# A change to a kernel

A Trainium2 kernel in raw Bass for eight cores. Each change is traced through the code before it is run; then its result is given, and at the end why.

## The inputs

From the reference program:

~~~python
kernel_name = 'mk_sandwich_d1_jaxref_2048_734a41'
def setup_inputs(seed: int = 0):
    np.random.seed(seed)
    _w = jnp.asarray
    def _L0_attn_setup():
        import jax, jax.numpy as jnp
        import numpy as np
        B, S, D, H = (2, 2048, 2048, 16)
        HD = D // H
        key = jax.random.key(seed)
        ks = jax.random.split(key, 5)
        scale = 0.02
        return {'hidden_states': jax.random.normal(ks[0], (B, S, D), dtype=jnp.float32), 'Wqkv_w': jax.random.normal(ks[1], (3 * D, D), dtype=jnp.float32) * scale, 'Wqkv_b': jax.random.normal(ks[2], (3 * D,), dtype=jnp.float32) * scale, 'out_w': jax.random.normal(ks[3], (D, D), dtype=jnp.float32) * scale, 'out_b': jax.random.normal(ks[4], (D,), dtype=jnp.float32) * scale}
    _L0_attn_in = _L0_attn_setup()
    def _L0_ffn_setup():
        import jax, jax.numpy as jnp
        import numpy as np
        LHS_BITS = 8
        RHS_BITS = 8
        def fake_quant(x, bits, axes):
            qmax = 2.0 ** (bits - 1) - 1.0
            amax = jnp.max(jnp.abs(x), axis=axes, keepdims=True)
            scale = jnp.where(amax > 0, amax / qmax, jnp.ones_like(amax))
            q = jnp.clip(jnp.round(x / scale), -qmax, qmax) * scale
            return x + jax.lax.stop_gradient(q - x)
        key = jax.random.key(seed)
        k1, k2, k3 = jax.random.split(key, 3)
        B, S, D, F = (4, 2048, 2048, 2048)
        x = jax.random.normal(k1, (B, S, D), dtype=jnp.float32)
        kernel = jax.random.normal(k2, (D, F), dtype=jnp.float32) * (1.0 / np.sqrt(D))
        bias = jax.random.normal(k3, (F,), dtype=jnp.float32) * 0.02
        return {'x': x, 'kernel': kernel, 'bias': bias}
    _L0_ffn_in = _L0_ffn_setup()
    _d = {
        "L0_attn_hidden_states": _L0_attn_in["hidden_states"],
        "L0_attn_Wqkv_w": _L0_attn_in["Wqkv_w"],
        "L0_attn_Wqkv_b": _L0_attn_in["Wqkv_b"],
        "L0_attn_out_w": _L0_attn_in["out_w"],
        "L0_attn_out_b": _L0_attn_in["out_b"],
        "L0_ffn_kernel": _L0_ffn_in["kernel"],
        "L0_ffn_bias": _L0_ffn_in["bias"],
    }
    _x0 = _d["L0_attn_hidden_states"]
    _d["L0_attn_hidden_states"] = jax.random.normal(jax.random.fold_in(jax.random.key(seed), 1), (4, 4096, 2048), dtype=_x0.dtype)
    del _x0
    return _d
~~~

## The kernel

This version passes the check below.

~~~python
import numpy as np
from contextlib import ExitStack
import concourse.bass as bass
import concourse.mybir as mybir
from concourse.bass_utils import run_bass_kernel_spmd
F32 = mybir.dt.float32
BF16 = mybir.dt.bfloat16
I32 = mybir.dt.int32
AF = mybir.ActivationFunctionType
OP = mybir.AluOpType
AX = mybir.AxisListType.X
B, S, D, H, HD = 4, 4096, 2048, 16, 128
TA, TO = 4096, 2048
DC = 16
SMS = 0.08838834764831845
NCORE = 8
def v_group(t, vg):
    if vg >= 2:
        return 256 + 32 * (vg - 2) + t
    if t >= 16:
        return 224 + 16 * vg + t - 16
    return 4 * vg + t if t < 4 else 2 * t + vg
def v_count(n):
    return n if n < 32 else n - 192
Q0, K0 = 32, 96
G_CHUNKS = [3, 3, 3, 3, 2, 3, 3, 3, 3, 3, 3]
G_FIRST = [sum(G_CHUNKS[:g]) for g in range(11)]
NG = 11
DEN_G = 4
NT = 64
HEADROOM = 60.0
ROUND = 12582912.0
def build_program():
    nc = bass.Bass("TRN2", target_bir_lowering=False)
    x_in = nc.dram_tensor("x", [TA, D], F32, kind="ExternalInput").ap()
    wqk = nc.dram_tensor("wqk", [128, 32 * 2048], F32, kind="ExternalInput").ap()
    wv_d = nc.dram_tensor("wv", [128, 4 * 8192], F32, kind="ExternalInput").ap()
    wo_d = nc.dram_tensor("wo", [128, 16 * 2048], F32, kind="ExternalInput").ap()
    kern_d = nc.dram_tensor("kern", [128, 16 * 2048], F32, kind="ExternalInput").ap()
    kernT_d = nc.dram_tensor("kernT", [128, 16 * 2048], F32, kind="ExternalInput").ap()
    bqkv_d = nc.dram_tensor("bqkv", [128, 48], F32, kind="ExternalInput").ap()
    bvrow_d = nc.dram_tensor("bvrow", [1, 2048], F32, kind="ExternalInput").ap()
    obrow_d = nc.dram_tensor("obrow", [1, 2048], F32, kind="ExternalInput").ap()
    fbrow_d = nc.dram_tensor("fbrow", [1, 2048], F32, kind="ExternalInput").ap()
    out_d = nc.dram_tensor("out", [TO, D], F32, kind="ExternalOutput").ap()
    khh = nc.dram_tensor("khh", [H, 128, TA], BF16, kind="Internal").ap()
    vhh = nc.dram_tensor("vhh", [32, 128, 2048], BF16, kind="Internal").ap()
    qhh = nc.dram_tensor("qhh", [H, 128, TO], BF16, kind="Internal").ap()
    ctxh = nc.dram_tensor("ctxh", [H, 128, TO], BF16, kind="Internal").ap()
    sksh = nc.dram_tensor("sksh", [2048], F32, kind="Internal").ap()
    skrh = nc.dram_tensor("skrh", [2048], F32, kind="Internal").ap()
    nqh = nc.dram_tensor("nqh", [H, TO], BF16, kind="Internal").ap()
    mkh = nc.dram_tensor("mkh", [4, 32], F32, kind="Internal").ap()
    nch = nc.dram_tensor("nch", [H, TO], BF16, kind="Internal").ap()
    bqh = nc.dram_tensor("bqh", [1, 2048], BF16, kind="Internal").ap()
    ctx = ExitStack()
    E = ctx.enter_context
    def sem(name):
        return E(nc.semaphore(name))
    def pair(name):
        return [sem(name + "0"), sem(name + "1")]
    stage_end = sem("stage_end")
    bias_ld, fb_ld = sem("bias_ld"), sem("fb_ld")
    kt_ld, kt_max = pair("kt_ld"), sem("kt_max")
    skale_ok, skale_st = sem("skale_ok"), sem("skale_st")
    const_ok, fbias_ok, fbias_st = sem("const_ok"), sem("fbias_ok"), sem("fbias_st")
    x_ld = pair("x_ld")
    ln1_v, ln1_s, ident_ok = sem("ln1_v"), sem("ln1_s"), sem("ident_ok")
    h1t_mm, h1t_ev = sem("h1t_mm"), sem("h1t_ev")
    w_ld = pair("w_ld")
    wv0_ld = [sem("wv0_ld%d" % i) for i in range(4)]
    wv_ld = [None, sem("wv1_ld"), sem("wv2_ld"), sem("wv3_ld")]
    bv_ld = sem("bv_ld")
    proj_mm, proj_ev = sem("proj_mm"), sem("proj_ev")
    qk_st = [sem("qk_st%d" % i) for i in range(4)]
    v_st = pair("v_st")
    sq_ok, nrm_mm, nrm_ev = sem("sq_ok"), sem("nrm_mm"), sem("nrm_ev")
    nq_st, kmax_ok, mk_st, bnd_ld = pair("nq_st"), sem("kmax_ok"), sem("mk_st"), sem("bnd_ld")
    bnd_v, bnd_s, shift_ok, shift_st = sem("bnd_v"), sem("bnd_s"), sem("shift_ok"), sem("shift_st")
    sk_ld = sem("sk_ld")
    k_ld, v_ld, q_ld = pair("k_ld"), pair("v_ld"), pair("q_ld")
    kern_ld, kern_q = sem("kern_ld"), sem("kern_q")
    s_mm, p_exp, pv_mm, ctx_ev = sem("s_mm"), sem("p_exp"), sem("pv_mm"), sem("ctx_ev")
    acc_ok, den_ok, den_mm, den_ev = sem("acc_ok"), sem("den_ok"), sem("den_mm"), sem("den_ev")
    ctx_st = [sem("ctx_st%d" % i) for i in range(4)]
    wo_ld = [sem("wo_ld%d" % i) for i in range(4)]
    ob_ld, bq_ld, ct_ld = sem("ob_ld"), sem("bq_ld"), pair("ct_ld")
    xr_ld = [sem("xr_ld%d" % i) for i in range(4)]
    out_mm, ffn_mm, xqt_mm, xqt_ev = sem("out_mm"), sem("ffn_mm"), sem("xqt_mm"), sem("xqt_ev")
    var_ok, rstd_ok, nm_ok, t_ok = sem("var_ok"), sem("rstd_ok"), sem("nm_ok"), sem("t_ok")
    m3_ok, c_ok, inv_ok, cs_ok, q_ok = sem("m3_ok"), sem("c_ok"), sem("inv_ok"), sem("cs_ok"), sem("q_ok")
    z_ev, zs_ok, zr_ok, ab_ok, u_ok = sem("z_ev"), sem("zs_ok"), sem("zr_ok"), sem("ab_ok"), sem("u_ok")
    out_ok, out_st = sem("out_ok"), pair("out_st")
    ones_f = E(nc.sbuf_tensor("ones_f", [1, 128], F32))
    ones_rbf = E(nc.sbuf_tensor("ones_rbf", [1, 128], BF16))
    epsv = E(nc.sbuf_tensor("epsv", [128, 1], F32))
    bqkv = E(nc.sbuf_tensor("bqkv_sb", [128, 48], F32))
    smal = E(nc.sbuf_tensor("smal", [128, 16], F32))
    sm1 = E(nc.sbuf_tensor("sm1", [1, 16], F32))
    skT = E(nc.sbuf_tensor("skT", [128, 16], F32))
    skpT = E(nc.sbuf_tensor("skpT", [128, 16], F32))
    skrT = E(nc.sbuf_tensor("skrT", [128, 16], F32))
    onesm = E(nc.sbuf_tensor("onesm", [128, 128], BF16))
    ident = E(nc.sbuf_tensor("ident", [128, 128], BF16))
    st1 = ExitStack()
    A1 = st1.enter_context
    h1fm = A1(nc.sbuf_tensor("h1fm", [128, 16 * 4096], BF16))
    wvb = [A1(nc.sbuf_tensor("wvb0", [128, 8192], BF16)), A1(nc.sbuf_tensor("wvb1", [128, 8192], BF16))]
    wfc = [A1(nc.sbuf_tensor("wfc0", [128, 2048], BF16)), A1(nc.sbuf_tensor("wfc1", [128, 2048], BF16))]
    bvB = A1(nc.sbuf_tensor("bvB", [128, 2048], BF16))
    qk = [A1(nc.sbuf_tensor("qk%d" % i, [128, 512], BF16)) for i in range(4)]
    sq = [A1(nc.sbuf_tensor("sq%d" % i, [128, 512], BF16)) for i in range(4)]
    vst = [A1(nc.sbuf_tensor("vst0", [128, 512], BF16)), A1(nc.sbuf_tensor("vst1", [128, 512], BF16))]
    nqrow = [A1(nc.sbuf_tensor("nqrow0", [128, 512], BF16)), A1(nc.sbuf_tensor("nqrow1", [128, 512], BF16))]
    nk2 = A1(nc.sbuf_tensor("nk2", [128, 32], F32))
    bn1 = A1(nc.sbuf_tensor("bn1", [128, 24], F32))
    mv1 = [A1(nc.sbuf_tensor("mv10", [128, 2], F32)), A1(nc.sbuf_tensor("mv11", [128, 2], F32))]
    nm1 = [A1(nc.sbuf_tensor("nm10", [128, 1], F32)), A1(nc.sbuf_tensor("nm11", [128, 1], F32))]
    rs1 = [A1(nc.sbuf_tensor("rs10", [128, 2], F32)), A1(nc.sbuf_tensor("rs11", [128, 2], F32))]
    st1x = ExitStack()
    xst = [st1x.enter_context(nc.sbuf_tensor("xst0", [128, 2048], F32)),
           st1x.enter_context(nc.sbuf_tensor("xst1", [128, 2048], F32))]
    h1t = st1x.enter_context(nc.sbuf_tensor("h1t", [128, 2048], BF16))
    st1x.close()
    ktst = [A1(nc.sbuf_tensor("ktst0", [128, 2048], F32)), A1(nc.sbuf_tensor("ktst1", [128, 2048], F32))]
    fb_row, bq_row = ktst[0][0:1, :], ktst[1][0:1, 0:1024].bitcast(BF16)
    kmax = A1(nc.sbuf_tensor("kmax", [128, 9], F32))
    bndq = A1(nc.sbuf_tensor("bndq", [128, 256], BF16))
    bnd = A1(nc.sbuf_tensor("bnd", [128, 256], F32))
    shift = A1(nc.sbuf_tensor("shift", [128, 256], BF16))
    st1.close()
    ps3 = ExitStack()
    psS = [ps3.enter_context(nc.psum_tensor("psS0", [128, 1536], F32)),
           ps3.enter_context(nc.psum_tensor("psS1", [128, 1536], F32))]
    psO = [ps3.enter_context(nc.psum_tensor("psO0", [128, 512], F32)),
           ps3.enter_context(nc.psum_tensor("psO1", [128, 512], F32))]
    ps3.close()
    ps1 = ExitStack()
    psT = ps1.enter_context(nc.psum_tensor("psT", [128, 2048], BF16))
    psN = [ps1.enter_context(nc.psum_tensor("psN0", [128, 512], F32)),
           ps1.enter_context(nc.psum_tensor("psN1", [128, 512], F32))]
    ps1.close()
    psY = E(nc.psum_tensor("psY", [128, 2048], F32))
    ps4 = ExitStack()
    psQ = ps4.enter_context(nc.psum_tensor("psQ", [128, 2048], BF16))
    ps4.close()
    psF = E(nc.psum_tensor("psF", [128, 2048], F32))
    psB = [psF[:, k * 512:(k + 1) * 512] for k in range(4)]
    st3a = ExitStack()
    kq = st3a.enter_context(nc.sbuf_tensor("kq", [128, 16 * 2048], BF16))
    wob3 = st3a.enter_context(nc.sbuf_tensor("wob3", [128, 8192], BF16))
    ctxt0 = st3a.enter_context(nc.sbuf_tensor("ctxt0", [128, 2048], BF16))
    st3 = ExitStack()
    A3 = st3.enter_context
    Kh = [A3(nc.sbuf_tensor("Kh0", [128, 4096], BF16))]
    Vh = [A3(nc.sbuf_tensor("Vh0", [128, 4096], BF16))]
    Qh = [A3(nc.sbuf_tensor("Qh0", [128, 2048], BF16))]
    negc = [A3(nc.sbuf_tensor("negc0", [128, 2048], BF16))]
    SKb = A3(nc.sbuf_tensor("SKb", [128, 2048], F32))
    RSKb = A3(nc.sbuf_tensor("RSKb", [128, 2048], F32))
    kst = A3(nc.sbuf_tensor("kst0", [128, 2048], F32))
    Kh.append(A3(nc.sbuf_tensor("Kh1", [128, 4096], BF16)))
    Vh.append(A3(nc.sbuf_tensor("Vh1", [128, 4096], BF16)))
    Qh.append(A3(nc.sbuf_tensor("Qh1", [128, 2048], BF16)))
    negc.append(A3(nc.sbuf_tensor("negc1", [128, 2048], BF16)))
    P = [A3(nc.sbuf_tensor("P%d" % i, [128, 3072 if i < 5 else 1536], BF16)) for i in range(6)]
    acc = A3(nc.sbuf_tensor("acc", [128, 3072], BF16))
    acc2 = A3(nc.sbuf_tensor("acc2", [128, 1536], BF16))
    acc3 = A3(nc.sbuf_tensor("acc3", [128, 512], BF16))
    accb = A3(nc.sbuf_tensor("accb", [128, 512], BF16))
    ctxst = [A3(nc.sbuf_tensor("ctxst0", [128, 512], BF16)), A3(nc.sbuf_tensor("ctxst1", [128, 512], BF16))]
    rden = A3(nc.sbuf_tensor("rden", [128, 512], F32))
    st3.close()
    st4 = ExitStack()
    A4 = st4.enter_context
    wob = [A4(nc.sbuf_tensor("wob%d" % i, [128, 8192], BF16)) for i in range(3)] + [wob3]
    ctxt = [ctxt0, A4(nc.sbuf_tensor("ctxt1", [128, 2048], BF16))]
    xt = [A4(nc.sbuf_tensor("xt%d" % i, [128, 2048], BF16)) for i in range(4)]
    xc = A4(nc.sbuf_tensor("xc", [128, 2048], F32))
    xq = A4(nc.sbuf_tensor("xq", [128, 2048], BF16))
    xqT = A4(nc.sbuf_tensor("xqT", [128, 2048], BF16))
    zt = [A4(nc.sbuf_tensor("zt0", [128, 2048], F32)), A4(nc.sbuf_tensor("zt1", [128, 2048], F32))]
    zq = A4(nc.sbuf_tensor("zq", [128, 2048], BF16))
    bqB = A4(nc.sbuf_tensor("bqB", [128, 2048], BF16))
    obr = A4(nc.sbuf_tensor("obr", [128, 512], BF16))
    bnO = A4(nc.sbuf_tensor("bnO", [128, 24], F32))
    bnX = A4(nc.sbuf_tensor("bnX", [128, 24], F32))
    bnZ = A4(nc.sbuf_tensor("bnZ", [128, 24], F32))
    mvO = A4(nc.sbuf_tensor("mvO", [128, 2], F32))
    mvX = A4(nc.sbuf_tensor("mvX", [128, 2], F32))
    mvZ = A4(nc.sbuf_tensor("mvZ", [128, 2], F32))
    var2 = A4(nc.sbuf_tensor("var2", [128, 2], F32))
    rstd2 = A4(nc.sbuf_tensor("rstd2", [128, 2], F32))
    nm = A4(nc.sbuf_tensor("nm", [128, 1], F32))
    m3 = A4(nc.sbuf_tensor("m3", [128, 1], F32))
    r3 = A4(nc.sbuf_tensor("r3", [128, 2], F32))
    amax = A4(nc.sbuf_tensor("amax", [128, 2], F32))
    sx = [A4(nc.sbuf_tensor("sx0", [128, 1], F32)), A4(nc.sbuf_tensor("sx1", [128, 1], F32))]
    zmax = A4(nc.sbuf_tensor("zmax", [128, 8], F32))
    za = A4(nc.sbuf_tensor("za", [128, 1], F32))
    zb = A4(nc.sbuf_tensor("zb", [128, 1], F32))
    st4.close()
    st3a.close()
    def sync_program(e):
        def load_ctx(i):
            e.dma_start(ctxt[i % 2][:].rearrange("p (h t) -> p h t", h=H),
                        ctxh[:, :, i * 128:(i + 1) * 128].transpose([1, 0, 2])).then_inc(ct_ld[i % 2], 16)
        def store_out(j):
            e.wait_ge(out_ok, j + 1)
            e.dma_start(out_d[j * 128:(j + 1) * 128, :], zt[j % 2][:]).then_inc(out_st[j % 2], 16)
        def load_x(i):
            if i >= 2:
                e.wait_ge(ln1_s, i - 1)
            e.dma_start(xst[i % 2][:], x_in[i * 128:(i + 1) * 128, :]).then_inc(x_ld[i % 2], 16)
        def store_v(t, vg):
            m = v_count(v_group(t, vg))
            e.wait_ge(proj_ev, v_group(t, vg) + 1)
            e.dma_start(vhh[t][:, vg * 512:(vg + 1) * 512], vst[m % 2][:]).then_inc(v_st[m % 2], 16)
        def store_norms(head):
            e.wait_ge(nrm_ev, head + 1)
            e.dma_start(nqh[head:head + 1, :].rearrange("o (r f) -> (o r) f", r=4),
                        nqrow[head % 2][0:128:32, :]).then_inc(nq_st[head % 2], 16)
        load_x(0)
        load_x(1)
        e.dma_start(bqkv[:], bqkv_d[:]).then_inc(bias_ld, 16)
        for k in range(4):
            e.wait_ge(wv0_ld[k], 16)
        load_x(2)
        load_x(3)
        e.wait_ge(wv_ld[1], 16)
        load_x(4)
        for t in range(4):
            store_v(t, 0)
        load_x(5)
        for t in range(4):
            store_v(t, 1)
        for t in range(4, 16):
            if t + 2 < 16:
                load_x(t + 2)
            store_v(t, 0)
            store_v(t, 1)
        load_x(16)
        load_x(17)
        for fc in range(16):
            for tt in range(4):
                n = Q0 + 4 * fc + tt
                e.wait_ge(proj_ev, n + 1)
                e.dma_start(qhh[fc, :, tt * 512:(tt + 1) * 512], qk[n % 4][:]).then_inc(qk_st[n % 4], 16)
            if fc + 18 < 32:
                load_x(fc + 18)
            if fc >= 1:
                store_norms(fc - 1)
        for fc in range(16):
            if fc == 0:
                e.wait_ge(ln1_s, 32)
            if fc >= 2:
                e.wait_ge(kt_max, fc - 1)
            e.dma_start(ktst[fc % 2][:], kernT_d[:, fc * 2048:(fc + 1) * 2048]).then_inc(kt_ld[fc % 2], 16)
            for tt in range(8):
                n = K0 + 8 * fc + tt
                e.wait_ge(proj_ev, n + 1)
                e.dma_start(khh[fc, :, tt * 512:(tt + 1) * 512], qk[n % 4][:]).then_inc(qk_st[n % 4], 16)
            if fc == 0:
                store_norms(15)
        e.wait_ge(kt_max, 16)
        e.dma_start(fb_row, fbrow_d[:]).then_inc(fb_ld, 16)
        e.wait_ge(skale_ok, 1)
        e.dma_start(sksh.rearrange("(c p) -> p c", p=128), skpT[:],
                    allow_slow_non_contiguous=True).then_inc(skale_st, 16)
        e.dma_start(skrh.rearrange("(c p) -> p c", p=128), skrT[:],
                    allow_slow_non_contiguous=True).then_inc(skale_st, 16)
        e.wait_ge(kmax_ok, 1)
        e.dma_start(mkh[:], nk2[0:128:32, :]).then_inc(mk_st, 16)
        e.wait_ge(nq_st[0], 128)
        e.wait_ge(nq_st[1], 128)
        e.dma_start(bndq[:], nqh.rearrange("h (b f) -> (h b) f", b=8)).then_inc(bnd_ld, 16)
        e.wait_ge(mk_st, 16)
        for head in range(H):
            e.dma_start(kmax[head * 8:(head + 1) * 8, 0:8].rearrange("p (r c) -> p r c", r=4),
                        mkh[:, 2 * head:2 * head + 2].partition_broadcast(8),
                        allow_slow_non_contiguous=True).then_inc(bnd_ld, 16)
        for t in range(16, 32):
            store_v(t, 0)
        e.wait_ge(fbias_ok, 1)
        e.dma_start(bqh[:], bq_row).then_inc(fbias_st, 16)
        e.wait_ge(shift_ok, 1)
        e.dma_start(nch.rearrange("h (b f) -> (h b) f", b=8), shift[:]).then_inc(shift_st, 16)
        for t in range(16, 32):
            store_v(t, 1)
        for vg in (2, 3):
            for t in range(32):
                store_v(t, vg)
        for k in range(4):
            e.wait_ge(qk_st[k], 16 * 48)
        e.wait_ge(v_st[0], 16 * 64)
        e.wait_ge(v_st[1], 16 * 64)
        e.wait_ge(skale_st, 32)
        e.wait_ge(fbias_st, 16)
        e.wait_ge(shift_st, 16)
        e.drain().then_inc(stage_end, 1)
        e.wait_ge(stage_end, 5)
        def load_head(h):
            p = h % 2
            if h >= 2:
                e.wait_ge(pv_mm, 4 * NG * (h - 1))
            e.dma_start(Kh[p][:], khh[h][:, :]).then_inc(k_ld[p], 16)
            e.dma_start(Vh[p][:], vhh[:, :, h * 128:(h + 1) * 128].transpose([1, 0, 2])).then_inc(v_ld[p], 16)
            e.dma_start(Qh[p][:], qhh[h][:, :]).then_inc(q_ld[p], 16)
            e.dma_start(negc[p][0:96:32, :], nch[h:h + 1, :].broadcast_to([3, TO])).then_inc(q_ld[p], 16)
        load_head(0)
        e.dma_start(SKb[:], sksh.rearrange("(o f) -> o f", o=1).broadcast_to([128, 2048])).then_inc(sk_ld, 16)
        e.dma_start(RSKb[:], skrh.rearrange("(o f) -> o f", o=1).broadcast_to([128, 2048])).then_inc(sk_ld, 16)
        for t in range(NT):
            h, qt = t // 4, t % 4
            if t % 3 == 0 and t < 48:
                if t >= 3:
                    e.wait_ge(kern_q, t // 3)
                e.dma_start(kst[:], kern_d[:, t // 3 * 2048:(t // 3 + 1) * 2048]).then_inc(kern_ld, 16)
            if qt == 0 and h + 1 < H:
                load_head(h + 1)
            e.wait_ge(ctx_ev, t + 1)
            e.dma_start(ctxh[h, :, qt * 512:(qt + 1) * 512], ctxst[t % 2][:]).then_inc(ctx_st[qt], 16)
            if t == 60:
                e.wait_ge(ctx_st[0], 256)
                load_ctx(0)
        e.wait_ge(stage_end, 8)
        e.dma_start(bqB[:], bqh.broadcast_to([128, 2048])).then_inc(bq_ld, 16)
        for i in range(1, 16):
            if i % 4 == 0:
                e.wait_ge(ctx_st[i // 4], 256)
            if i >= 2:
                e.wait_ge(out_mm, 4 * (i - 1))
            load_ctx(i)
            if i >= 4:
                store_out(i - 4)
        for i in range(12, 16):
            store_out(i)
        e.wait_ge(out_st[0], 128)
        e.wait_ge(out_st[1], 128)
    def gpsimd_program(e):
        e.memset(ident[:], 1.0)
        e.drain()
        e.affine_select(ident[:], ident[:], [[-1, 128]], OP.is_equal, 0.0, base=0,
                        channel_multiplier=1).then_inc(ident_ok, 1)
        for k in range(4):
            e.dma_start(wvb[0][:, k * 2048:(k + 1) * 2048], wv_d[:, k * 2048:(k + 1) * 2048]).then_inc(wv0_ld[k], 16)
        e.dma_start(bvB[:], bvrow_d[:].broadcast_to([128, 2048])).then_inc(bv_ld, 16)
        e.wait_ge(x_ld[1], 32)
        e.dma_start(wvb[1][:], wv_d[:, 8192:16384]).then_inc(wv_ld[1], 16)
        e.wait_ge(x_ld[0], 16 * 7)
        for fc in range(32):
            if fc >= 2:
                e.wait_ge(proj_mm, Q0 + 4 * (fc - 1) if fc <= 17 else K0 + 8 * (fc - 17))
            e.dma_start(wfc[fc % 2][:], wqk[:, fc * 2048:(fc + 1) * 2048]).then_inc(w_ld[fc % 2], 16)
        e.wait_ge(proj_mm, v_group(31, 0) + 1)
        e.dma_start(wvb[0][:], wv_d[:, 2 * 8192:3 * 8192]).then_inc(wv_ld[2], 16)
        e.wait_ge(proj_mm, v_group(31, 1) + 1)
        e.dma_start(wvb[1][:], wv_d[:, 3 * 8192:]).then_inc(wv_ld[3], 16)
        e.drain().then_inc(stage_end, 1)
        e.wait_ge(stage_end, 5)
        wo_v = wo_d.rearrange("p (dc f) -> p dc f", dc=16)
        def load_wo(fg):
            e.dma_start(wob[fg][:].rearrange("p (dc f) -> p dc f", dc=16),
                        wo_v[:, :, fg * 512:(fg + 1) * 512]).then_inc(wo_ld[fg], 16)
        load_wo(3)
        e.wait_ge(pv_mm, 4 * NG * 15)
        e.wait_ge(kern_q, 16)
        load_wo(0)
        load_wo(1)
        load_wo(2)
        e.wait_ge(stage_end, 8)
        e.dma_start(obr[0:128:32, :], obrow_d.rearrange("o (r f) -> (o r) f", r=4)).then_inc(ob_ld, 16)
        for i in range(16):
            if i >= 4:
                e.wait_ge(out_ok, i - 3)
            e.dma_start(xt[i % 4][:], x_in[i * 128:(i + 1) * 128, :]).then_inc(xr_ld[i % 4], 16)
    def tensor_program(e):
        def turn(i):
            e.wait_ge(ln1_s, i + 1)
            if i >= 1:
                e.wait_ge(h1t_ev, i)
            for dc in range(DC):
                tr = e.transpose(psT[:, dc * 128:(dc + 1) * 128], h1t[:, dc * 128:(dc + 1) * 128], ident[:])
            tr.then_inc(h1t_mm, 1)
        def project_v(t, vg):
            n = v_group(t, vg)
            e.wait_ge(h1t_ev, t + 1)
            if n >= 4:
                e.wait_ge(proj_ev, n - 3)
            for dc in range(DC):
                if n == 0 and dc % 4 == 0:
                    e.wait_ge(wv0_ld[dc // 4], 16)
                mm = e.matmul(psB[n % 4], h1fm[:, dc * 4096 + t * 128:dc * 4096 + (t + 1) * 128],
                              wvb[vg % 2][:, dc * 512:(dc + 1) * 512], start=(dc == 0), stop=(dc == DC - 1))
            mm.then_inc(proj_mm, 1)
        def project_qk(n, fc, tt):
            e.wait_ge(proj_ev, n - 3)
            for dc in range(DC):
                mm = e.matmul(psB[n % 4], wfc[fc % 2][:, dc * 128:(dc + 1) * 128],
                              h1fm[:, dc * 4096 + tt * 512:dc * 4096 + (tt + 1) * 512],
                              start=(dc == 0), stop=(dc == DC - 1))
            mm.then_inc(proj_mm, 1)
        def norms(u):
            e.wait_ge(sq_ok, u + 1)
            if u >= 2:
                e.wait_ge(nrm_ev, u - 1)
            for k in range(4):
                mm = e.matmul(psN[u % 2][32 * k:32 * k + 32, :], onesm[:, 0:32], sq[k][:],
                              start=True, stop=True, tile_position=(0, 32 * k), skip_group_check=True)
            mm.then_inc(nrm_mm, 1)
        e.wait_ge(ident_ok, 1)
        turn(0)
        for t in range(4):
            if t < 3:
                turn(t + 1)
            project_v(t, 0)
        e.wait_ge(wv_ld[1], 16)
        for t in range(4):
            if t == 2:
                turn(4)
            project_v(t, 1)
        for t in range(4, 16):
            if t < 15:
                turn(t + 1)
            project_v(t, 0)
            project_v(t, 1)
        for fc in range(16):
            e.wait_ge(w_ld[fc % 2], 16 * (fc // 2 + 1))
            for tt in range(4):
                project_qk(Q0 + 4 * fc + tt, fc, tt)
            turn(16 + fc)
            if fc >= 1:
                norms(fc - 1)
        for fc in range(16):
            e.wait_ge(w_ld[fc % 2], 16 * (8 + fc // 2 + 1))
            if fc == 0:
                e.wait_ge(h1t_ev, 32)
            for half in range(2):
                for tt in range(4 * half, 4 * half + 4):
                    project_qk(K0 + 8 * fc + tt, fc, tt)
                norms(15 + 2 * fc + half)
        for t in range(16, 32):
            project_v(t, 0)
            if t == 16:
                norms(47)
        for t in range(16, 32):
            project_v(t, 1)
        for vg in (2, 3):
            e.wait_ge(wv_ld[vg], 16)
            for t in range(32):
                project_v(t, vg)
        e.drain().then_inc(stage_end, 1)
        e.wait_ge(stage_end, 5)
        def values(n):
            t, g = n // NG, n % NG
            h = t // 4
            if g == 0:
                if t >= 2:
                    e.wait_ge(ctx_ev, t - 1)
                if t % 4 == 0:
                    e.wait_ge(v_ld[h % 2], 16 * (h // 2 + 1))
            for j in range(G_CHUNKS[g]):
                kc = G_FIRST[g] + j
                col = j * 512 + (G_CHUNKS[g - 1] * 512 if g % 2 else 0)
                mm = e.matmul(psO[t % 2][:], Vh[h % 2][:, kc * 128:(kc + 1) * 128], P[g // 2][:, col:col + 512],
                              start=(kc == 0), stop=(kc == 31), skip_group_check=True)
            mm.then_inc(pv_mm, 1)
        n = 0
        for t in range(NT):
            h, qt = t // 4, t % 4
            p = h % 2
            if qt == 0:
                e.wait_ge(k_ld[p], 16 * (h // 2 + 1))
                e.wait_ge(q_ld[p], 32 * (h // 2 + 1))
            for g in range(NG):
                if n >= 2:
                    e.wait_ge(p_exp, n - 1)
                if t >= 1 and g == DEN_G:
                    e.wait_ge(den_ok, t)
                    e.matmul(psS[n % 2][:, 1024:1536], onesm[:], accb[:], start=True, stop=True).then_inc(den_mm, 1)
                if t >= 1 and g == DEN_G + 2:
                    e.wait_ge(den_ev, t)
                for j in range(G_CHUNKS[g]):
                    r = 32 * j
                    e.matmul(psS[n % 2][:, j * 512:(j + 1) * 512], onesm[r:r + 1, :],
                             negc[p][r:r + 1, qt * 512:(qt + 1) * 512], start=True, stop=False)
                for j in range(G_CHUNKS[g]):
                    kc = G_FIRST[g] + j
                    mm = e.matmul(psS[n % 2][:, j * 512:(j + 1) * 512], Kh[p][:, kc * 128:(kc + 1) * 128],
                                  Qh[p][:, qt * 512:(qt + 1) * 512], start=False, stop=True)
                mm.then_inc(s_mm, 1)
                if n >= 2:
                    values(n - 2)
                n += 1
        e.wait_ge(p_exp, n)
        values(n - 2)
        values(n - 1)
        e.wait_ge(den_ok, NT)
        e.matmul(psS[0][:, 1024:1536], onesm[:], accb[:], start=True, stop=True).then_inc(den_mm, 1)
        e.drain().then_inc(stage_end, 1)
        e.wait_ge(stage_end, 8)
        e.wait_ge(ob_ld, 16)
        for i in range(18):
            if i < 16:
                e.wait_ge(ct_ld[i % 2], 16 * (i // 2 + 1))
                if i >= 1:
                    e.wait_ge(t_ok, i)
                for fg in range(4):
                    r = 32 * fg
                    e.matmul(psY[:, fg * 512:(fg + 1) * 512], onesm[r:r + 1, :], obr[r:r + 1, :],
                             start=True, stop=False, tile_position=(r, 0))
                for fg in range(4):
                    e.wait_ge(wo_ld[fg], 16)
                    for dc in range(DC):
                        mm = e.matmul(psY[:, fg * 512:(fg + 1) * 512], ctxt[i % 2][:, dc * 128:(dc + 1) * 128],
                                      wob[fg][:, dc * 512:(dc + 1) * 512], start=False, stop=(dc == DC - 1))
                    mm.then_inc(out_mm, 1)
            if i >= 2:
                j = i - 2
                e.wait_ge(xqt_ev, 2 * (j + 1))
                for fg in range(4):
                    if j >= 1:
                        e.wait_ge(z_ev, 4 * (j - 1) + fg + 1)
                    for dc in range(DC):
                        mm = e.matmul(psF[:, fg * 512:(fg + 1) * 512], xqT[:, dc * 128:(dc + 1) * 128],
                                      kq[:, dc * 2048 + fg * 512:dc * 2048 + (fg + 1) * 512],
                                      start=(dc == 0), stop=(dc == DC - 1))
                    mm.then_inc(ffn_mm, 1)
            if 1 <= i <= 16:
                e.wait_ge(q_ok, i)
                if i >= 2:
                    e.wait_ge(z_ev, 4 * (i - 2) + 2)
                for dc in range(DC):
                    tr = e.transpose(psQ[:, dc * 128:(dc + 1) * 128], xq[:, dc * 128:(dc + 1) * 128], ident[:])
                    if dc % 8 == 7:
                        tr.then_inc(xqt_mm, 1)
    def vector_program(v):
        v.memset(ones_f[:], 1.0)
        v.memset(ones_rbf[:], 1.0)
        v.memset(epsv[:], 1e-5)
        v.memset(smal[:], 0.0)
        v.memset(onesm[:], 1.0)
        v.memset(sm1[:], 0.0).then_inc(const_ok, 1)
        def layer_norm(i):
            v.wait_ge(x_ld[i % 2], 16 * (i // 2 + 1))
            if i >= 2:
                v.wait_ge(ln1_s, i - 1)
            for c in range(4):
                v.bn_stats(bn1[:, c * 6:(c + 1) * 6], xst[i % 2][:, c * 512:(c + 1) * 512])
            v.drain()
            v.bn_aggr(mv1[i % 2][:], bn1[:])
            v.drain()
            v.tensor_scalar_mul(nm1[i % 2][:], mv1[i % 2][:, 0:1], -1.0).then_inc(ln1_v, 1)
            v.drain()
        def evict_v(t, vg):
            n = v_group(t, vg)
            m = v_count(n)
            if m >= 2:
                v.wait_ge(v_st[m % 2], 16 * (m // 2))
            v.wait_ge(proj_mm, n + 1)
            v.tensor_add(vst[m % 2][:], psB[n % 4], bvB[:, vg * 512:(vg + 1) * 512]).then_inc(proj_ev, 1)
        def evict_qk(n, fc):
            if n >= Q0 + 4:
                v.wait_ge(qk_st[n % 4], 16 * ((n - Q0) // 4))
            v.wait_ge(proj_mm, n + 1)
            if n % 4 == 0:
                v.drain()
            v.tensor_scalar(qk[n % 4][:], psB[n % 4], bqkv[:, fc:fc + 1], None, OP.add).then_inc(proj_ev, 1)
        def squares(u):
            if u >= 1:
                v.wait_ge(nrm_mm, u)
            v.drain()
            for k in range(4):
                sqr = v.tensor_mul(sq[k][:], qk[k][:], qk[k][:])
            sqr.then_inc(sq_ok, 1)
        def keep_norms(u):
            v.wait_ge(nrm_mm, u + 1)
            if u < 16:
                if u >= 2:
                    v.wait_ge(nq_st[u % 2], 16 * (u // 2))
                v.tensor_copy(nqrow[u % 2][:], psN[u % 2][:]).then_inc(nrm_ev, 1)
            else:
                v.reduce_max(nk2[:, u - 16:u - 15], psN[u % 2][:], axis=AX).then_inc(nrm_ev, 1)
        layer_norm(0)
        layer_norm(1)
        layer_norm(2)
        v.wait_ge(bv_ld, 16)
        for t in range(4):
            if t == 0:
                layer_norm(3)
            evict_v(t, 0)
            if t == 2:
                layer_norm(4)
        for t in range(4):
            if t == 2:
                layer_norm(5)
            evict_v(t, 1)
        for t in range(4, 16):
            if t + 2 < 16:
                layer_norm(t + 2)
            evict_v(t, 0)
            evict_v(t, 1)
        v.wait_ge(bias_ld, 16)
        for fc in range(16):
            layer_norm(16 + fc)
            for tt in range(4):
                evict_qk(Q0 + 4 * fc + tt, fc)
            squares(fc)
            if fc >= 1:
                keep_norms(fc - 1)
        for fc in range(16):
            for half in range(2):
                u = 16 + 2 * fc + half
                for tt in range(4 * half, 4 * half + 4):
                    evict_qk(K0 + 8 * fc + tt, 16 + fc)
                squares(u)
                keep_norms(u - 1)
            v.wait_ge(kt_ld[fc % 2], 16 * (fc // 2 + 1))
            v.reduce_max(skT[:, fc:fc + 1], ktst[fc % 2][:], axis=AX,
                         apply_absolute_value=True).then_inc(kt_max, 1)
        v.drain()
        v.tensor_scalar_max(skT[:], skT[:], 1e-30)
        v.drain()
        v.reciprocal(skrT[:], skT[:])
        v.drain()
        v.tensor_scalar_mul(skrT[:], skrT[:], 127.0)
        v.tensor_scalar_mul(skpT[:], skT[:], 1.0 / 127.0).then_inc(skale_ok, 1)
        evict_v(16, 0)
        keep_norms(47)
        v.drain().then_inc(kmax_ok, 1)
        evict_v(17, 0)
        v.wait_ge(fb_ld, 16)
        v.reduce_max(sm1[0:1, 0:1], fb_row, axis=AX, apply_absolute_value=True)
        v.drain()
        v.tensor_scalar(sm1[0:1, 1:2], sm1[0:1, 0:1], 1.0 / 127.0, 1e-30, OP.mult, OP.max)
        v.drain()
        v.reciprocal(sm1[0:1, 2:3], sm1[0:1, 1:2])
        v.drain()
        v.tensor_scalar(fb_row, fb_row, sm1[0:1, 2:3], None, OP.mult)
        evict_v(18, 0)
        v.drain()
        v.tensor_scalar(fb_row, fb_row, ROUND, ROUND, OP.add, OP.subtract)
        v.drain()
        v.tensor_scalar(bq_row, fb_row, sm1[0:1, 1:2], None, OP.mult).then_inc(fbias_ok, 1)
        for t in range(19, 32):
            evict_v(t, 0)
            if t == 24:
                v.wait_ge(bnd_ld, 16 * 17)
                v.reduce_max(kmax[:, 8:9], kmax[:, 0:8], axis=AX)
                v.drain()
                v.tensor_scalar(bnd[:], bndq[:], kmax[:, 8:9], 1e-12, OP.mult, OP.max).then_inc(bnd_v, 1)
            if t == 28:
                v.wait_ge(bnd_s, 1)
                v.tensor_scalar(shift[:], bnd[:], -1.01, HEADROOM / SMS, OP.mult, OP.add).then_inc(shift_ok, 1)
        for t in range(16, 32):
            evict_v(t, 1)
        for vg in (2, 3):
            for t in range(32):
                evict_v(t, vg)
        v.drain().then_inc(stage_end, 1)
        v.wait_ge(stage_end, 5)
        v.wait_ge(sk_ld, 32)
        def quant_kernel(h, step):
            if step == 0:
                v.wait_ge(kern_ld, 16 * (h + 1))
                v.tensor_mul(kst[:], kst[:], RSKb[:])
                v.drain()
            elif step == 1:
                v.tensor_scalar(kst[:], kst[:], ROUND, ROUND, OP.add, OP.subtract)
                v.drain()
            elif step == 2:
                v.tensor_mul(kq[:, h * 2048:(h + 1) * 2048], kst[:], SKb[:]).then_inc(kern_q, 1)
        def normalise_context(t, slot):
            h, qt = t // 4, t % 4
            v.wait_ge(den_mm, t + 1)
            v.drain()
            v.tensor_copy(rden[:], psS[slot][:, 1024:1536]).then_inc(den_ev, 1)
            v.drain()
            v.reciprocal(rden[:], rden[:])
            v.wait_ge(pv_mm, NG * (t + 1))
            if t >= 2:
                v.wait_ge(ctx_st[(t - 2) % 4], 16 * ((t - 2) // 4 + 1))
            v.drain()
            v.tensor_mul(ctxst[t % 2][:], psO[t % 2][:], rden[:]).then_inc(ctx_ev, 1)
        for t in range(NT):
            n = t * NG
            if t >= 1:
                normalise_context(t - 1, (n + DEN_G) % 2)
            v.wait_ge(p_exp, n + 4)
            v.tensor_add(acc[:], P[0][:], P[1][:]).then_inc(acc_ok, 1)
            if t < 48:
                quant_kernel(t // 3, t % 3)
            v.wait_ge(p_exp, n + 6)
            v.drain()
            v.tensor_add(acc[:, 0:2560], acc[:, 0:2560], P[2][:, 0:2560]).then_inc(acc_ok, 1)
            v.wait_ge(p_exp, n + 8)
            v.drain()
            v.tensor_add(acc[:], acc[:], P[3][:]).then_inc(acc_ok, 1)
            v.wait_ge(p_exp, n + 10)
            v.drain()
            v.tensor_add(acc[:], acc[:], P[4][:]).then_inc(acc_ok, 1)
            v.drain()
            v.tensor_add(acc2[:], acc[:, 0:1536], acc[:, 1536:3072])
            v.wait_ge(p_exp, n + 11)
            v.drain()
            v.tensor_add(acc2[:], acc2[:], P[5][:]).then_inc(acc_ok, 1)
            v.drain()
            v.tensor_add(acc3[:], acc2[:, 0:512], acc2[:, 512:1024])
            v.drain()
            v.tensor_add(accb[:], acc3[:], acc2[:, 1024:1536]).then_inc(den_ok, 1)
        normalise_context(NT - 1, 0)
        v.drain().then_inc(stage_end, 1)
        v.wait_ge(stage_end, 8)
        v.memset(var2[:], 1.0)
        v.wait_ge(bq_ld, 16)
        def stats(into, of, c):
            return v.bn_stats(into[:, c * 6:(c + 1) * 6], of[:, c * 512:(c + 1) * 512])
        def project_stats(i, c):
            if i < 16:
                v.wait_ge(out_mm, 4 * i + c + 1)
                stats(bnO, psY, c)
        def relu_scale(j):
            v.drain()
            v.reduce_max(zmax[:, 4:5], zmax[:, 0:4], axis=AX)
            v.drain()
            v.tensor_scalar(zmax[:, 5:6], zmax[:, 4:5], 1.0 / 127.0, 1e-30, OP.mult, OP.max)
            v.drain()
            v.reciprocal(zmax[:, 6:7], zmax[:, 5:6]).then_inc(zs_ok, 1)
        def input_scale(j):
            v.wait_ge(c_ok, j + 1)
            v.reduce_max(amax[:, 0:1], xc[:], axis=AX, apply_absolute_value=True)
            v.drain()
            v.tensor_scalar(amax[:, 0:1], amax[:, 0:1], 1.0 / 127.0, 1e-30, OP.mult, OP.max)
            v.drain()
            v.reciprocal(amax[:, 1:2], amax[:, 0:1]).then_inc(inv_ok, 1)
            v.tensor_mul(sx[j % 2][:], amax[:, 0:1], r3[:, 1:2])
        def round_input(j):
            v.wait_ge(cs_ok, j + 1)
            if j >= 1:
                v.wait_ge(xqt_mm, 2 * j)
            v.tensor_scalar(xq[:], xc[:], ROUND, ROUND, OP.add, OP.subtract).then_inc(q_ok, 1)
        def round_output(j):
            v.wait_ge(zr_ok, j + 1)
            v.tensor_scalar(zq[:], zt[j % 2][:], ROUND, ROUND, OP.add, OP.subtract)
            v.drain()
            for c in range(4):
                stats(bnZ, zq, c)
        def variances(i):
            v.drain()
            if i < 16:
                v.bn_aggr(mvO[:], bnO[:])
            if i >= 3:
                v.bn_aggr(mvZ[:], bnZ[:])
            v.drain()
            if i < 16:
                v.tensor_copy(var2[:, 0:1], mvO[:, 1:2])
            if i >= 3:
                v.tensor_scalar(var2[:, 1:2], mvZ[:, 1:2], zmax[:, 5:6], zmax[:, 5:6], OP.mult, OP.mult)
            v.drain().then_inc(var_ok, 1)
        def evict_ffn(j, c):
            if 0 <= j < 16:
                z = zt[j % 2][:, c * 512:(c + 1) * 512]
                if j >= 2 and c == 0:
                    v.wait_ge(out_st[j % 2], 16 * (j // 2))
                v.wait_ge(ffn_mm, 4 * j + c + 1)
                v.scalar_tensor_tensor(z, psF[:, c * 512:(c + 1) * 512], sx[j % 2][:, 0:1],
                                       bqB[:, c * 512:(c + 1) * 512], OP.mult, OP.add).then_inc(z_ev, 1)
                v.drain()
                v.reduce_max(zmax[:, c:c + 1], z, axis=AX)
        for i in range(19):
            j = i - 3
            project_stats(i, 0)
            if j >= 0:
                relu_scale(j)
            if 1 <= i <= 16:
                input_scale(i - 1)
            project_stats(i, 1)
            if j >= 0:
                round_output(j)
            project_stats(i, 2)
            if 1 <= i <= 16:
                round_input(i - 1)
            project_stats(i, 3)
            if i < 16 or j >= 0:
                variances(i)
            evict_ffn(i - 2, 0)
            if i < 16 or j >= 0:
                v.wait_ge(rstd_ok, i + 1)
            if i < 16:
                v.scalar_tensor_tensor(nm[:], mvO[:, 0:1], -1.0, rstd2[:, 0:1], OP.mult, OP.mult).then_inc(nm_ok, 1)
            if j >= 0:
                v.tensor_mul(za[:], zmax[:, 5:6], rstd2[:, 1:2])
                v.drain()
                v.scalar_tensor_tensor(zb[:], mvZ[:, 0:1], -1.0, za[:], OP.mult, OP.mult).then_inc(ab_ok, 1)
            evict_ffn(i - 2, 1)
            if i < 16:
                v.wait_ge(t_ok, i + 1)
                v.wait_ge(xr_ld[i % 4], 16 * (i // 4 + 1))
                v.tensor_add(xt[i % 4][:], xc[:], xt[i % 4][:])
                v.drain()
                for c in range(4):
                    stats(bnX, xt[i % 4], c)
                v.drain()
                v.bn_aggr(mvX[:], bnX[:])
                v.drain()
                v.tensor_scalar_mul(m3[:], mvX[:, 0:1], -1.0).then_inc(m3_ok, 1)
            evict_ffn(i - 2, 2)
            if j >= 0:
                v.wait_ge(u_ok, j + 1)
                v.tensor_add(zt[j % 2][:], zt[j % 2][:], xt[j % 4][:]).then_inc(out_ok, 1)
            evict_ffn(i - 2, 3)
    def scalar_program(s):
        h1fm_v = h1fm[:].rearrange("p (c t) -> p c t", c=16)
        def move_h1(i):
            s.wait_ge(h1t_mm, i + 1)
            s.activation(h1fm_v[:, :, i * 128:(i + 1) * 128], psT[:].rearrange("p (c t) -> p c t", c=16),
                         AF.Copy).then_inc(h1t_ev, 1)
        s.wait_ge(const_ok, 1)
        for i in range(33):
            if i >= 16:
                move_h1(i - 1)
            if i < 32:
                rs, nm_i = rs1[i % 2], nm1[i % 2]
                s.wait_ge(ln1_v, i + 1)
                s.activation(rs[:, 0:1], mv1[i % 2][:, 1:2], AF.Ln, bias=epsv[:, 0:1])
                s.drain()
                s.activation(rs[:, 0:1], rs[:, 0:1], AF.Exp, scale=-0.5)
                s.drain()
                s.activation(rs[:, 1:2], nm_i[:], AF.Identity, scale=rs[:, 0:1])
                s.drain()
            if i >= 1:
                s.wait_ge(h1t_mm, i)
            if i < 32:
                s.activation(h1t[:], xst[i % 2][:], AF.Identity, bias=rs[:, 1:2], scale=rs[:, 0:1]).then_inc(ln1_s, 1)
            if 1 <= i < 16:
                move_h1(i - 1)
        s.wait_ge(bnd_v, 1)
        s.activation(bnd[:], bnd[:], AF.Ln)
        s.drain()
        s.activation(bnd[:], bnd[:], AF.Exp, scale=0.5).then_inc(bnd_s, 1)
        s.drain().then_inc(stage_end, 1)
        s.wait_ge(stage_end, 5)
        n = 0
        for t in range(NT):
            h, qt = t // 4, t % 4
            for g in range(NG):
                s.wait_ge(s_mm, n + 1)
                if t >= 1 and g in (0, 4, 6, 8, 10):
                    s.wait_ge(acc_ok, 5 * (t - 1) + (1 if g == 0 else g // 2))
                w = G_CHUNKS[g] * 512
                col = G_CHUNKS[g - 1] * 512 if g % 2 else 0
                s.activation(P[g // 2][:, col:col + w], psS[n % 2][:, 0:w], AF.Exp,
                             scale=SMS).then_inc(p_exp, 1)
                n += 1
        s.drain().then_inc(stage_end, 1)
        s.wait_ge(stage_end, 8)
        xqT_v = xqT[:].rearrange("p (k f) -> p k f", k=2)
        for i in range(19):
            j = i - 3
            if 2 <= i <= 17:
                for k in range(2):
                    s.wait_ge(xqt_mm, 2 * (i - 2) + k + 1)
                    s.activation(xqT_v[:, k, :], psQ[:, k * 1024:(k + 1) * 1024], AF.Copy).then_inc(xqt_ev, 1)
            if j >= 0:
                s.wait_ge(zs_ok, j + 1)
                s.activation(zt[j % 2][:], zt[j % 2][:], AF.Relu, scale=zmax[:, 6:7]).then_inc(zr_ok, 1)
            if 1 <= i <= 16:
                s.wait_ge(inv_ok, i)
                s.activation(xc[:], xc[:], AF.Identity, scale=amax[:, 1:2]).then_inc(cs_ok, 1)
            if i < 16 or j >= 0:
                s.wait_ge(var_ok, i + 1)
                s.activation(rstd2[:], var2[:], AF.Ln, bias=epsv[:, 0:1])
                s.drain()
                s.activation(rstd2[:], rstd2[:], AF.Exp, scale=-0.5).then_inc(rstd_ok, 1)
            if i < 16:
                s.wait_ge(nm_ok, i + 1)
                s.activation(xc[:], psY[:], AF.Identity, bias=nm[:, 0:1], scale=rstd2[:, 0:1]).then_inc(t_ok, 1)
            if j >= 0:
                s.wait_ge(ab_ok, j + 1)
                s.activation(zt[j % 2][:], zq[:], AF.Identity, bias=zb[:, 0:1], scale=za[:, 0:1]).then_inc(u_ok, 1)
            if i < 16:
                s.wait_ge(m3_ok, i + 1)
                s.activation(xc[:], xt[i % 4][:], AF.Identity, bias=m3[:, 0:1])
                s.activation(r3[:, 0:1], mvX[:, 1:2], AF.Ln, bias=epsv[:, 0:1])
                s.drain()
                s.activation(r3[:, 1:2], r3[:, 0:1], AF.Exp, scale=-0.5).then_inc(c_ok, 1)
    with nc.Block() as blk:
        @blk.sync
        def _(eng):
            sync_program(eng)
        @blk.gpsimd
        def _(eng):
            gpsimd_program(eng)
        @blk.tensor
        def _(eng):
            tensor_program(eng)
        @blk.vector
        def _(eng):
            vector_program(eng)
        @blk.scalar
        def _(eng):
            scalar_program(eng)
    ctx.close()
    return nc
def _arrange(inputs):
    Wqkv = np.asarray(inputs["L0_attn_Wqkv_w"], np.float32)
    Wo = np.asarray(inputs["L0_attn_out_w"], np.float32)
    bq = np.asarray(inputs["L0_attn_Wqkv_b"], np.float32)
    ob = np.asarray(inputs["L0_attn_out_b"], np.float32)
    kern = np.asarray(inputs["L0_ffn_kernel"], np.float32)
    fb = np.asarray(inputs["L0_ffn_bias"], np.float32)
    WqkvT = Wqkv.T
    wqk = np.ascontiguousarray(
        WqkvT[:, :4096].reshape(16, 128, 32, 128).transpose(1, 2, 0, 3)
        .reshape(128, 32 * 2048))
    wv = np.ascontiguousarray(
        WqkvT[:, 4096:].reshape(16, 128, 4, 512).transpose(1, 2, 0, 3)
        .reshape(128, 4 * 8192))
    wo = np.ascontiguousarray(
        Wo.T.reshape(16, 128, 2048).transpose(1, 0, 2).reshape(128, 16 * 2048))
    kn = np.ascontiguousarray(
        kern.reshape(16, 128, 2048).transpose(1, 0, 2).reshape(128, 16 * 2048))
    kt = np.ascontiguousarray(
        kern.T.reshape(16, 128, 2048).transpose(1, 0, 2).reshape(128, 16 * 2048))
    bqkv = np.ascontiguousarray(bq[:6144].reshape(48, 128).T)
    return {
        "wqk": wqk, "wv": wv, "wo": wo, "kern": kn, "kernT": kt,
        "bqkv": bqkv,
        "bvrow": np.ascontiguousarray(bq[4096:6144][None, :]),
        "obrow": np.ascontiguousarray(ob[None, :]),
        "fbrow": np.ascontiguousarray(fb[None, :]),
    }
def kernel(L0_attn_hidden_states, L0_attn_Wqkv_w, L0_attn_Wqkv_b,
           L0_attn_out_w, L0_attn_out_b, L0_ffn_kernel, L0_ffn_bias):
    x = np.asarray(L0_attn_hidden_states, np.float32)
    shared = _arrange(dict(
        L0_attn_Wqkv_w=L0_attn_Wqkv_w, L0_attn_Wqkv_b=L0_attn_Wqkv_b,
        L0_attn_out_w=L0_attn_out_w, L0_attn_out_b=L0_attn_out_b,
        L0_ffn_kernel=L0_ffn_kernel, L0_ffn_bias=L0_ffn_bias))
    nc = build_program()
    in_maps = []
    for c in range(NCORE):
        seq, half = c // 2, c % 2
        own = x[seq, half * 2048:(half + 1) * 2048, :]
        par = x[seq, (1 - half) * 2048:(2 - half) * 2048, :]
        xa = np.ascontiguousarray(np.concatenate([own, par], axis=0))
        m = {"x": xa}
        m.update(shared)
        in_maps.append(m)
    res = run_bass_kernel_spmd(nc, in_maps, core_ids=list(range(NCORE)))
    out = np.empty((4, 4096, 2048), np.float32)
    for c in range(NCORE):
        seq, half = c // 2, c % 2
        out[seq, half * 2048:(half + 1) * 2048, :] = res.results[c]["out"]
    return out
~~~

## The check

Each version is built for the chip and then run in the instruction-level simulator with its race detector on. The run must end, and the outputs must be finite and agree with the reference within bounds. A version can fail by a data race, a semaphore race, a deadlock, NaN or inf, wrong values, a read of memory that it has not written, or a refusal by the build. The simulator fills memory that was never written with NaN and refuses most reads of bytes that still belong to an earlier tile.

## Change 1, to the kernel above

~~~diff
--- before.py
+++ after.py
@@ -23,10 +23,10 @@
 def v_count(n):
     return n if n < 32 else n - 192
 Q0, K0 = 32, 96
-G_CHUNKS = [3, 3, 3, 3, 2, 3, 3, 3, 3, 3, 3]
+G_CHUNKS = [3, 3, 3, 3, 3, 3, 2, 3, 3, 3, 3]
 G_FIRST = [sum(G_CHUNKS[:g]) for g in range(11)]
 NG = 11
-DEN_G = 4
+DEN_G = 6
 NT = 64
 HEADROOM = 60.0
 ROUND = 12582912.0
@@ -684,18 +684,18 @@
             v.tensor_mul(ctxst[t % 2][:], psO[t % 2][:], rden[:]).then_inc(ctx_ev, 1)
         for t in range(NT):
             n = t * NG
-            if t >= 1:
-                normalise_context(t - 1, (n + DEN_G) % 2)
             v.wait_ge(p_exp, n + 4)
             v.tensor_add(acc[:], P[0][:], P[1][:]).then_inc(acc_ok, 1)
             if t < 48:
                 quant_kernel(t // 3, t % 3)
             v.wait_ge(p_exp, n + 6)
             v.drain()
-            v.tensor_add(acc[:, 0:2560], acc[:, 0:2560], P[2][:, 0:2560]).then_inc(acc_ok, 1)
+            v.tensor_add(acc[:], acc[:], P[2][:]).then_inc(acc_ok, 1)
+            if t >= 1:
+                normalise_context(t - 1, (n + DEN_G) % 2)
             v.wait_ge(p_exp, n + 8)
             v.drain()
-            v.tensor_add(acc[:], acc[:], P[3][:]).then_inc(acc_ok, 1)
+            v.tensor_add(acc[:, 0:2560], acc[:, 0:2560], P[3][:, 0:2560]).then_inc(acc_ok, 1)
             v.wait_ge(p_exp, n + 10)
             v.drain()
             v.tensor_add(acc[:], acc[:], P[4][:]).then_inc(acc_ok, 1)
~~~

### Trace

1. The hunks in order. Hunk 1: `G_CHUNKS` moves its 2-chunk group from g=4 to g=6, and `DEN_G` goes from 4 to 6; this touches `G_FIRST`, the `psS` columns, the `P` columns and the slot of the denominator matmul. Hunk 2: on the vector queue, `normalise_context(t - 1, ...)` moves from before the first `acc` add to after the second; the third add is narrowed to 2560 columns and the second widened to 3072. Semaphores involved include `den_mm`, `den_ev`, `ctx_ev`, `acc_ok`, `p_exp`, `pv_mm`, `den_ok`.

2. Chunk layout. The sum is 10·3+2 = 32, and `G_FIRST` = 0,3,6,9,12,15,18,20,23,26,29, so kc still covers 0..31. Group 6 writes `P[3]` columns 0:1024 (w=1024). Group 7 has col = `G_CHUNKS[6]*512` = 1024 and w=1536, ending at 2560. `values` uses the same col expression. `P[2]` is now filled to 3072 by g=4 and g=5; its size is 3072. `P[3]` 2560:3072 is never written, and the narrowed add reads only `P[3][:, 0:2560]`. The denominators fold correctly: in `acc`, 2560 is five 512 blocks, all summed blockwise.

3. Denominator slot. The matmul at g=6 writes `psS[n % 2][:, 1024:1536]` with n = 11t+6. Group 6 itself uses columns 0:1024 only, so the third bank is free. The vector slot is `(n + DEN_G) % 2` with n=11t, the same parity. Who read that bank last? Group 4's exp with w=1536; the wait `p_exp >= n-1` at group 6 covers exp of group n-2. The next writer is group 8, guarded by `if t >= 1 and g == DEN_G + 2: e.wait_ge(den_ev, t)`, before its matmuls. Group 8 is ≤ 10, so the guard exists. Scalar's group 6 reads 0:1024, other banks. The bank is safe.

4. Does the wait cycle close? For t=1 the vector queue does: wait `p_exp` 15, add; quant; wait `p_exp` 17 (groups 0..5), add, `acc_ok` = 7; then normalise(0) waits `den_mm` 1. Tensor reaches g=6 of t=1 after `p_exp >= 16`, then `den_ok` 1, which vector incremented at the end of t=0. Scalar's group 4 waits `acc_ok >= 5*0+2`, group 0 `acc_ok >= 1`: all from t=0. So p_exp 17 depends on s_mm 17, which tensor issues before g=6 of t=1.

5. Between them sits `values(n-2)`. At tile 1, tensor at loop group g issues values of flat n-2; values with g==0 waits `ctx_ev >= t-1` for t>=2. For t=2, at loop n=24 (g=2), values(22) waits `ctx_ev` 1, produced by normalise(0) during vector t=1. normalise(0) needs `pv_mm >= 11`, issued at n=12 of t=1; satisfied before g=6. normalise(1) in vector t=2 increments `ctx_ev` 2, awaited by values(33) at loop n=35, t=3. normalise(1) needs `den_mm` 2 at t=2's g=6 (n=28) and `pv_mm` 22 at n=23. No cycle: tensor at n=35 is later than all of them.

6. Vector's t=1 following items: `p_exp >= n+8` needs groups 6, 7 exp; group 8 on tensor waits `den_ev` 1, which normalise(0) gives before that. Scalar group 6 at t waits `acc_ok >= 5(t-1)+3`, the prior tile's third add: P[3] read. Group 8 waits +4, group 10 waits +5. Counts per tile remain five. Does the `P[2]` rewriting stay covered? Group 4 waits count 5(t-1)+2, the widened second add. P[0] rewrite waits +1. Closed.

7. `P` against `values` reads: scalar at group n writes P[g//2] of the next tile; its wait `s_mm >= n+1` follows in tensor order matmuls after values(n-3). P[3] rewritten at n+11 for group n: values(n) is long before. Group 7 writes beside 1024:2560 while values(6) may read 0:1024; disjoint.

8. `accb` lifetime: the denominator matmul of t-1 reads `accb` at g=6 of t; vector rewrites `accb` at the end of t, after normalise(t-1) waited `den_mm >= t`. `acc3` and `acc2` are vector-local. Before the move normalise preceded the adds; now it still precedes the `accb` write. `rden` is used only within it.

9. The moved neighbours. Second add writes `acc`; normalise begins with a wait and `v.drain()`, then touches `rden`; after it, `wait`, `v.drain()`, third add reads `acc`. Quant steps end in a drain, and `kst`, `kq` are not touched by normalise. Each read-after-write has a drain; in `rden` copy, `drain`, reciprocal, `drain`, multiply.

10. `psO[t%2]` and `ctxst`. normalise(t-1) reads `psO[(t-1)%2]` after `pv_mm >= 11t`; tile t+1 start waits `ctx_ev >= t`. Values of tile t use the other bank. `ctxst` waits on `ctx_st[(t-2)%4]`; the sync queue waits `ctx_ev >= t+1` in order, with `kern_q`: at tile t=3, sync waits `kern_q` 1 from vector t=2, before `ctx_ev` 4. At t=3m, `kst` load m is issued on sync after `ctx_ev` 3m, and that is normalise(3m-1), inside vector tile 3m.

11. That order needs following. Sync iteration t=3 is reached only after `e.wait_ge(ctx_ev, 3)` of iteration 2, and then issues `dma_start(kst...)` giving `kern_ld` 32. `ctx_ev` 3 comes from normalise(2), which vector now runs in tile 3 after `quant_kernel(1, 0)`. That step does `v.wait_ge(kern_ld, 16 * (h + 1))` = 32. Vector waits on the load, sync waits on `ctx_ev` 3, and vector supplies it only past the wait. Before the change normalise(2) came first in tile 3. No other increment of `ctx_ev` or `kern_ld` exists. For h=0 the load is issued at t=0 without a wait, so the stop is first at t=3.

12. Consequence: vector stops in tile 3 at `kern_ld` 32, sync at `ctx_ev` 3, tensor at g=6 is free on `den_ok` 3 but then `den_ev` 3 at g=8 stops it, and scalar follows. This is certain on every schedule. The banks, columns and counts of steps 2 to 10 hold, so the forecast is a deadlock at tile 3.

Verdict before the run: it deadlocks (chance of passing: 3 in 100).

### Result

The version deadlocked.

~~~text
DeadlockException: Deadlock detected!
simulate(): machine quiescent with 5 timeline(s) still parked — deadlock:
  Core 0: DVE waits for SP, SP waits for DVE.
  Core 0: DVE is stuck at I-19380 (EventSemaphore, just before kernel.py:666): kern_ld (Sem155) is 16 and must be >= 32. SP I-877 (DMACopy, kernel.py:318) would add 16, but comes 3 instructions after I-874, where SP is stuck; 14 more instructions would add to it.
  Core 0: SP is stuck at I-874 (EventSemaphore, just before kernel.py:322): ctx_ev (Sem160) is 2 and must be >= 3. DVE I-19394 (TensorTensor, kernel.py:684) would add 1, but comes 14 instructions after I-19380, where DVE is stuck; 61 more instructions would add to it.
  Core 0: ACT is stuck at I-22899 (EventSemaphore, just before kernel.py:852): s_mm (Sem157) is 41 and must be >= 42. PE I-8166 (Matmult, kernel.py:489) would add 1, but comes 6 instructions after I-8160, where PE is stuck; 662 more instructions would add to it.
  Core 0: PL is stuck at I-1250 (EventSemaphore, just before kernel.py:363): pv_mm (Sem159) is 39 and must be >= 660. PE I-8168 (Matmult, kernel.py:465) would add 1, but comes 8 instructions after I-8160, where PE is stuck; 664 more instructions would add to it.
  Core 0: PE is stuck at I-8160 (EventSemaphore, just before kernel.py:485): den_ev (Sem164) is 2 and must be >= 3. DVE I-19388 (TensorCopy, kernel.py:677) would add 1, but comes 8 instructions after I-19380, where DVE is stuck; 61 more instructions would add to it.
~~~

## Trying a fix

Step 11 found it: DVE holds at `kern_ld` 16 of 32, SP at `ctx_ev` 2 of 3; the PE, ACT and Pool lines follow. `quant_kernel` must run after `normalise_context` has released SP, so its call moves below the moved normalisation.

~~~diff
--- before.py
+++ after.py
@@ -687,6 +687,4 @@
             v.wait_ge(p_exp, n + 4)
             v.tensor_add(acc[:], P[0][:], P[1][:]).then_inc(acc_ok, 1)
-            if t < 48:
-                quant_kernel(t // 3, t % 3)
             v.wait_ge(p_exp, n + 6)
             v.drain()
@@ -694,4 +692,6 @@
             if t >= 1:
                 normalise_context(t - 1, (n + DEN_G) % 2)
+            if t < 48:
+                quant_kernel(t // 3, t % 3)
             v.wait_ge(p_exp, n + 8)
             v.drain()
~~~

In tile 3, `normalise_context(2, ...)` now gives `ctx_ev` 3 before the wait for `kern_ld` 32, and sync finds `kern_q` 1 already supplied by tile 2. The same order holds at every third tile. Counts and buffers stay as they were, and a drain still separates each dependent add. The remaining risk is a fault in the new bank or column layout that the deadlock hid; the traced slots, widths and guards agree, so it looks small. Chance of passing: 94 in 100.

The patched version passed the check.

The pass confirms that the patch cures the cycle and that the new chunk layout works with it; no run tested those hunks alone, and the patched version was not run on a chip. "`quant_kernel` must run after" is too strong: issuing the `kst` load ahead of sync's previous `ctx_ev` wait would also break the cycle. Given up is quantisation between the first two adds; steps 1 and 2 moved too, though the `kern_ld` wait is in step 0.

## Why change 1 failed

The rule comes from the code: each queue meets its waits in order, so work that raises a count must not stand behind a wait whose supplier waits for that count. In the first kernel `normalise_context` opened each vector tile from tile 1 on, before `quant_kernel`, so the increment of `ctx_ev` that sync needed did not stand behind the wait for `kern_ld`. A chip would hang too: the Trainium skill's hang-debugging page lists unsatisfiable semaphore waits as a cause.

The trace in hindsight. The forecast before the run was right, and step 11 decided it. Step 12's tensor stop at g=8 agrees too: `s_mm` at 41 means that flat groups 0 to 40 are done, and the next, 41, is 3*11 + 8.

Step 9 is false in "Quant steps end in a drain": steps 0 and 1 do, but step 2 ends in `v.tensor_mul(kq...` with `.then_inc(kern_q, 1)`. This is harmless, because normalise does not touch `kst` or `kq`.

The deadlock stopped the first run in tile 3, so it did not test the bank and column claims of steps 2 and 3 beyond that point. The patched version keeps those lines and ran through all the tiles.

To carry over. When work that raises a semaphore is moved past a wait on the same queue, find the instruction that meets that wait on the other queue and check whether it sits, directly or through further queues, behind a wait for the moved increment. Check every trip, since a first trip that is issued without a wait can hide the cycle.
